# Filler matmuls on the tensor engine during the start-up phase, fed from a constant region of the probability ring

A Trainium2 kernel in raw Bass, reviewed for correctness before it was run.

## The reference

~~~python
import numpy as np
import jax
import jax.numpy as jnp
def _softmax(x, axis=-1):
    return jax.nn.softmax(x, axis=axis)
def _gelu(x):
    return jax.nn.gelu(x, approximate=True)
def _silu(x):
    return jax.nn.silu(x)
def _sigmoid(x):
    return jax.nn.sigmoid(x)
def _layernorm(x, axis=-1, eps=1e-05):
    m = jnp.mean(x, axis=axis, keepdims=True)
    v = jnp.var(x, axis=axis, keepdims=True)
    return (x - m) / jnp.sqrt(v + eps)
def _scatter_add(tgt, idx, src, axis=0):
    return tgt.at[idx].add(src)
def _segment_sum(src, seg, n):
    return jax.ops.segment_sum(src, seg, n)
kernel_name = 'mk_decoder_preln_d1_seqx_r8_279111'
def setup_inputs(seed: int=0):
    np.random.seed(seed)
    _w = jnp.asarray
    def _rec_inputs():
        import jax
        import jax.numpy as jnp
        _rk = jax.random.key(seed)
        x = 7.22e-05 + 1 * jax.random.normal(jax.random.fold_in(_rk, 1), (16, 100, 128), jnp.float32)
        _lenS = 100 - jax.random.randint(jax.random.fold_in(_rk, 7), (16,), 0, max(1, 100 // 4) + 1, jnp.int32)
        _lenS2 = 1444 - jax.random.randint(jax.random.fold_in(_rk, 8), (16,), 0, max(1, 1444 // 4) + 1, jnp.int32)
        _ctx_768P = jax.random.normal(jax.random.fold_in(_rk, 11), (16, 16, 96), jnp.float32)
        _ctx_768c = jax.random.dirichlet(jax.random.fold_in(_rk, 511), 0.3 * jnp.ones((16,), jnp.float32), (16, 1444))
        _ctx_768t = jnp.einsum('bsk,bkd->bsd', _ctx_768c, _ctx_768P)
        _ctx_768t = _ctx_768t * jax.lax.rsqrt(jnp.mean(jnp.square(_ctx_768t)) + 1e-12) * 0.953939
        ctx_768 = 2.09791e-05 + 1.00001 * (_ctx_768t + 0.3 * jax.random.normal(jax.random.fold_in(_rk, 611), (16, 1444, 96), jnp.float32))
        return (x, ctx_768)
    x, ctx_768 = _rec_inputs()
    def _L0_attn_setup():
        import jax, jax.numpy as jnp
        import numpy as np
        B, M, D = (4, 256, 128)
        def _rope_tables(m, d):
            i = jnp.arange(d // 2, dtype=jnp.float32)
            phi = jnp.power(10000.0, -2.0 * (i - 1.0) / d)
            pos = jnp.arange(m, dtype=jnp.float32)
            ang = pos[:, None] * phi[None, :]
            return (jnp.cos(ang), jnp.sin(ang))
        def _apply_rope(t, cos, sin):
            te = t[..., 0::2]
            to = t[..., 1::2]
            oe = te * cos + to * sin
            oo = -te * sin + to * cos
            return jnp.stack([oe, oo], axis=-1).reshape(t.shape)
        key = jax.random.key(seed)
        k1, k2, k3, k4 = jax.random.split(key, 4)
        x = jax.random.normal(k1, (B, M, D), dtype=jnp.float32)
        scale = 0.02
        wq = jax.random.normal(k2, (D, D), dtype=jnp.float32) * scale
        wk = jax.random.normal(k3, (D, D), dtype=jnp.float32) * scale
        wv = jax.random.normal(k4, (D, D), dtype=jnp.float32) * scale
        return {'x': x, 'wq': wq, 'wk': wk, 'wv': wv}
    _L0_attn_all = _L0_attn_setup()
    _L0_attn_in = {k: v for k, v in _L0_attn_all.items() if k in ('wq', 'wk', 'wv')}
    del _L0_attn_all
    def _L0_xattn_setup():
        import jax, jax.numpy as jnp
        import numpy as np
        HEADS = 16
        DIM_HEAD = 64
        key = jax.random.key(seed)
        ks = jax.random.split(key, 7)
        B, Nq, Dq = (4, 256, 128)
        Nk, Dc = (128, 96)
        inner = HEADS * DIM_HEAD
        sq = 1.0 / np.sqrt(Dq)
        sc = 1.0 / np.sqrt(Dc)
        si = 1.0 / np.sqrt(inner)
        return {'x': jax.random.normal(ks[0], (B, Nq, Dq), dtype=jnp.float32), 'context': jax.random.normal(ks[1], (B, Nk, Dc), dtype=jnp.float32), 'Wq': jax.random.normal(ks[2], (Dq, inner), dtype=jnp.float32) * sq, 'Wk': jax.random.normal(ks[3], (Dc, inner), dtype=jnp.float32) * sc, 'Wv': jax.random.normal(ks[4], (Dc, inner), dtype=jnp.float32) * sc, 'Wo': jax.random.normal(ks[5], (inner, Dq), dtype=jnp.float32) * si, 'bo': jax.random.normal(ks[6], (Dq,), dtype=jnp.float32) * 0.01}
    _L0_xattn_all = _L0_xattn_setup()
    _L0_xattn_in = {k: v for k, v in _L0_xattn_all.items() if k in ('Wq', 'Wk', 'Wv', 'Wo', 'bo')}
    del _L0_xattn_all
    def _L0_ffn_setup():
        import jax, jax.numpy as jnp
        import numpy as np
        B, S, D_IN, D_OUT = (16, 512, 128, 128)
        ACT_BITS = 8
        QB = float(2 ** (ACT_BITS - 1) - 1)
        key = jax.random.key(seed)
        k1, k2, k3 = jax.random.split(key, 3)
        x = jax.random.normal(k1, (B, S, D_IN), dtype=jnp.float32)
        ternary_weight = jax.random.randint(k2, (D_OUT, D_IN), 0, 3, dtype=jnp.int32)
        bias = jax.random.normal(k3, (D_OUT,), dtype=jnp.float32)
        act_scale = (jnp.max(jnp.abs(x)) / QB).astype(jnp.float32)
        return {'x': x, 'ternary_weight': ternary_weight, 'bias': bias, 'act_scale': act_scale}
    _L0_ffn_all = _L0_ffn_setup()
    _L0_ffn_in = {k: v for k, v in _L0_ffn_all.items() if k in ('ternary_weight', 'bias', 'act_scale')}
    del _L0_ffn_all
    return {'x': x, 'ctx_768': ctx_768, 'L0_attn_wq': _L0_attn_in['wq'], 'L0_attn_wk': _L0_attn_in['wk'], 'L0_attn_wv': _L0_attn_in['wv'], 'L0_xattn_Wq': _L0_xattn_in['Wq'], 'L0_xattn_Wk': _L0_xattn_in['Wk'], 'L0_xattn_Wv': _L0_xattn_in['Wv'], 'L0_xattn_Wo': _L0_xattn_in['Wo'], 'L0_xattn_bo': _L0_xattn_in['bo'], 'L0_ffn_ternary_weight': _L0_ffn_in['ternary_weight'], 'L0_ffn_bias': _L0_ffn_in['bias'], 'L0_ffn_act_scale': _L0_ffn_in['act_scale']}
def reference(x, ctx_768, L0_attn_wq, L0_attn_wk, L0_attn_wv, L0_xattn_Wq, L0_xattn_Wk, L0_xattn_Wv, L0_xattn_Wo, L0_xattn_bo, L0_ffn_ternary_weight, L0_ffn_bias, L0_ffn_act_scale):
    import jax
    import jax.numpy as jnp
    def _L0_attn_ref(x, wq, wk, wv):
        import jax, jax.numpy as jnp
        import numpy as np
        B, M, D = (4, 256, 128)
        def _rope_tables(m, d):
            i = jnp.arange(d // 2, dtype=jnp.float32)
            phi = jnp.power(10000.0, -2.0 * (i - 1.0) / d)
            pos = jnp.arange(m, dtype=jnp.float32)
            ang = pos[:, None] * phi[None, :]
            return (jnp.cos(ang), jnp.sin(ang))
        def _apply_rope(t, cos, sin):
            te = t[..., 0::2]
            to = t[..., 1::2]
            oe = te * cos + to * sin
            oo = -te * sin + to * cos
            return jnp.stack([oe, oo], axis=-1).reshape(t.shape)
        b, m, d = x.shape
        q = x @ wq.T
        k = x @ wk.T
        v = x @ wv.T
        cos, sin = _rope_tables(m, d)
        qr = _apply_rope(q, cos, sin)
        kr = _apply_rope(k, cos, sin)
        scores = jnp.einsum('bqd,bkd->bqk', qr, kr) / jnp.sqrt(jnp.float32(d))
        causal = jnp.tril(jnp.ones((m, m), dtype=bool))
        scores = jnp.where(causal[None, :, :], scores, jnp.finfo(scores.dtype).min)
        attn = jax.nn.softmax(scores, axis=-1)
        return jnp.einsum('bqk,bkd->bqd', attn, v)
    def _L0_xattn_ref(x, context, Wq, Wk, Wv, Wo, bo):
        import jax, jax.numpy as jnp
        import numpy as np
        HEADS = 16
        DIM_HEAD = 64
        B, Nq, _ = x.shape
        Nk = context.shape[1]
        h, dh = (HEADS, DIM_HEAD)
        q = (x @ Wq).reshape(B, Nq, h, dh)
        k = (context @ Wk).reshape(B, Nk, h, dh)
        v = (context @ Wv).reshape(B, Nk, h, dh)
        scale = 1.0 / jnp.sqrt(jnp.asarray(dh, dtype=x.dtype))
        scores = jnp.einsum('bqhd,bkhd->bhqk', q, k) * scale
        attn = jax.nn.softmax(scores, axis=-1)
        out = jnp.einsum('bhqk,bkhd->bqhd', attn, v).reshape(B, Nq, h * dh)
        return out @ Wo + bo
    def _L0_ffn_ref(x, ternary_weight, bias, act_scale):
        import jax, jax.numpy as jnp
        import numpy as np
        B, S, D_IN, D_OUT = (16, 512, 128, 128)
        ACT_BITS = 8
        QB = float(2 ** (ACT_BITS - 1) - 1)
        scale = jnp.maximum(act_scale, 1e-05)
        x_int = jnp.clip(jnp.round(x / scale), -QB, QB)
        x_dq = jnp.nan_to_num(x_int * scale, nan=0.0, posinf=10000.0, neginf=-10000.0)
        w = ternary_weight.astype(jnp.float32) - 1.0
        return jnp.einsum('bsi,oi->bso', x_dq, w) + bias
    x = x + _L0_attn_ref(_layernorm(x, axis=-1), L0_attn_wq, L0_attn_wk, L0_attn_wv)
    x = x + _L0_xattn_ref(_layernorm(x, axis=-1), ctx_768, L0_xattn_Wq, L0_xattn_Wk, L0_xattn_Wv, L0_xattn_Wo, L0_xattn_bo)
    x = x + _L0_ffn_ref(_layernorm(x, axis=-1), L0_ffn_ternary_weight, L0_ffn_bias, L0_ffn_act_scale)
    return x
_drawn_inputs = setup_inputs
def setup_inputs(seed=0):
    import zlib
    import numpy as np
    out = dict(_drawn_inputs(seed))
    spreads = {}
    factors = {'L0_attn_wq': 8.0, 'L0_attn_wk': 8.0, 'L0_xattn_bo': 4.075}
    for name, (base, spread) in spreads.items():
        noise = np.random.default_rng([zlib.crc32(name.encode()), seed]).standard_normal(out[name].shape)
        drawn = base * np.exp(spread * noise) if base else spread * noise
        out[name] = jnp.asarray(drawn.astype(out[name].dtype))
    for name, factor in factors.items():
        out[name] = (out[name] * factor).astype(out[name].dtype)
    return out
~~~

## The kernel before

This version passed the check below.

Parts that the change does not touch are left out, as marked.

~~~python
from contextlib import ExitStack
import concourse.bass as bass
from concourse import mybir
COPIES = [(0, 36, "hi"), (0, 28, "lo"), (0, 36, "hi"), (28, 8, "lo")]
LOW_AT = 64
def decoder_layer(nc, x_in, ctx_in, ctx_last_in, ctxT_in, wself_in, wqT_in, wkT_in, wvT_in, wo_in, bo_in,
                  tern_in, fbias_in, ascale_in, cos_in, sin_in, last_in, out):
    F32, F32R, I32 = mybir.dt.float32, mybir.dt.float32r, mybir.dt.int32
    ALU, ACT, AX = mybir.AluOpType, mybir.ActivationFunctionType, mybir.AxisListType
    B, S, D = x_in.shape
    NK, DC = ctx_in.shape[1:]
    DH, H, _ = wqT_in.shape
    T = B * S
    P = nc.NUM_PARTITIONS
    Q = H * S
    NCH = -(-NK // P)
    FULL = NK // P
    REST = NK - FULL * P
    ROWS = sum(keys for _, keys, _ in COPIES)
    NT = FULL * P + ROWS
    BLK = 4 * S
    PAIR = 2 * BLK
    NP = Q // PAIR
    STEPS = NP * NCH
    LAG = 2
    RING = 3
    QT = -(-Q // P)
    FIRST = -(-PAIR // P)
    PIECES = 3
    PW = 482
    PAT = [0, PW, NK - PW]
    QB = H // 4
    PARTS = 4
    EPS = 1e-5
    MAGIC = 1.5 * 2.0 ** 23
    QMAX = 127.0
    FLT_MAX = 3.4028234663852886e38
    LOOPED = B - 4
    assert STEPS % RING == 0 and STEPS % 2 == 0 and Q % PAIR == 0 and BLK <= 512
    assert sum(keys for _, keys, kind in COPIES if kind == "lo") == REST and ROWS <= P
    assert LOW_AT == sum(keys for _, keys, _ in COPIES[:2]) and COPIES[0][1] == COPIES[2][1] == REST
    with ExitStack() as stack:
        def sb(name, shape, dt=F32):
            return stack.enter_context(nc.sbuf_tensor(name, shape, dt))
        def two(name, shape, dt=F32):
            return [sb(f"{name}{i}", shape, dt) for i in range(2)]
        def sem(name):
            return stack.enter_context(nc.semaphore(name))
        X = sb("X", [S, B, D])
        M = sb("M", [D, H, DC])
        G = sb("G", [DC, H, D])
        wqT = sb("wqT", [DH, H, D])
        wkT = sb("wkT", [DH, H, DC])
        wvT = sb("wvT", [DH, H, DC])
        wo = sb("wo", [DH, H, D])
        ident = sb("ident", [P, P])
        wself = sb("wself", [D, 5, D])
        cosT = sb("cosT", [D, S])
        sinT = sb("sinT", [D, S])
        mask = sb("mask", [S, S])
        bo_bc = sb("bo_bc", [S, D])
        fb_bc = sb("fb_bc", [S, D])
        tern = sb("tern", [D, D], I32)
        wffn = sb("wffn", [D, D])
        scl = sb("scl", [S, 4])
        eps = sb("eps", [S, 1])
        minus_half = sb("minus_half", [S, 1])
        q_hi = two("q_hi", [DC + 1, Q], F32R)
        q_lo = two("q_lo", [DC, Q], F32R)
        cT_hi = two("cT_hi", [DC + 1, NCH * P], F32R)
        cT_lo = two("cT_lo", [DC, NCH * P], F32R)
        cN_hi = two("cN_hi", [P, NCH, DC + 2], F32R)
# ... lines 73 to 77 left out
        pr_hi = sb("pr_hi", [P, RING, PAIR], F32R)
        pr_lo = sb("pr_lo", [P, RING, PAIR], F32R)
        maxes = sb("maxes", [P, QT, PIECES])
        negmax = sb("negmax", [P, QT])
# ... lines 82 to 92 left out
        xnT = two("xnT", [D, S])
        rt = sb("rt", [D, 2, S])
        rt2 = sb("rt2", [D, 2, S])
        qk = two("qk", [D, 2, S])
        V = two("V", [S, D])
        sc = two("sc", [S, S])
        nsmax = two("nsmax", [S, 1])
        ssum = two("ssum", [S, 1])
        rT = sb("rT", [S, H])
        acc = sb("acc", [S, D])
        rsum = two("rsum", [S, 1])
        prT = two("prT", [S, S])
        x1 = two("x1", [S, D])
        xn2 = two("xn2", [S, D])
        x2T = two("x2T", [D, S])
        x2 = sb("x2", [S, D])
        x2b = sb("x2b", [S, D])
        xq = sb("xq", [S, D])
        xneg = sb("xneg", [S, D])
        xdT = sb("xdT", [D, S])
        result = two("result", [S, D])
        banks = stack.enter_context(nc.psum_tensor("banks", [P, 8, 512], F32))
        ST, OUT, MISC = 0, 4, 6
        block = stack.enter_context(nc.Block())
        x_in_s, x_rest_s = sem("x_in_s"), sem("x_rest_s")
        self_in_s = sem("self_in_s")
        last_in_s = sem("last_in_s")
        wqk_in_s, wvo_in_s = sem("wqk_in_s"), sem("wvo_in_s")
        ffn_in_s = sem("ffn_in_s")
        ctx_in_s = sem("ctx_in_s")
        row_a_in_s = sem("row_a_in_s")
        row_in_s = sem("row_in_s")
        sums_in_s = sem("sums_in_s")
        rrow_in_s = sem("rrow_in_s")
        out_s = sem("out_s")
        const_s = sem("const_s")
        mg_ready = sem("mg_ready")
        st_ready = sem("st_ready")
        pv_done = sem("pv_done")
        misc_ready = sem("misc_ready")
        max0_ready = sem("max0_ready")
        m_done, g_done = sem("m_done"), sem("g_done")
        hi_done, exp_done = sem("hi_done"), sem("exp_done")
        o_evac = sem("o_evac")
        qhi_done = sem("qhi_done")
        cThi_done, cNhi_done = sem("cThi_done"), sem("cNhi_done")
        sexp_done = sem("sexp_done")
        vchain = sem("vchain")
        lo_done = sem("lo_done")
        misc_free = sem("misc_free")
        max0_done = sem("max0_done")
        last_done = sem("last_done")
        negmax_a_done = sem("negmax_a_done")
        negmax_done, recip_done = sem("negmax_done"), sem("recip_done")
        rope_done, smax_done = sem("rope_done"), sem("smax_done")
        stats_done = [sem(f"stats{i}_done") for i in (1, 2, 3)]
        xn1_done, xn2_done, xd_done = sem("xn1_done"), sem("xn2_done"), sem("xd_done")
        wffn_done = sem("wffn_done")
        pchain = sem("pchain")
        cTlo_done, cNlo_done, on_done = sem("cTlo_done"), sem("cNlo_done"), sem("on_done")
        rstd_done = [sem(f"rstd{i}_done") for i in (1, 2, 3)]
        x1b_done, x2b_done = sem("x1b_done"), sem("x2b_done")
        def at_least(eng, s, value):
            if not isinstance(value, int) or value > 0:
                eng.wait_ge(s, value)
        SELF = ("T1", "QK", "V", "S", "PT", "AO", "T2")
        START = [("T1", 0), ("T1", 1), ("QK", 0), ("V", 0), ("QK", 1), ("V", 1), ("S", 0), ("S", 1),
                 ("PT", 0), ("PT", 1), ("AO", 0), ("T2", 0)] + [("q", j) for j in range(QB)] + [
                 ("AO", 1), ("T2", 1), ("negmax_a", 0)]
        NSTART = len(START)
        INPUT = {"QK": ("T1",), "V": ("T1",), "AO": ("PT",), "q": ("T2",), "F": ("T3",)}
        GBANKS = [OUT, OUT + 1, MISC, MISC + 1]
        BETWEEN = {0: ("q", 2), 1: ("q", 3), 2: ("AO", 1), 4: ("T2", 1)}
        MAXES = [0, 2, 1, 1, 1, 2, 2, 3, 2, 3, 2, 2, 1, 4, 2, 1, 2, 1, 2, 2, 3]
        MAX_END = len(MAXES)
        AT = {s: [] for s in range(STEPS)}
# ... lines 169 to 179 left out
        LATE = ("q", "y")
# ... lines 181 to 186 left out
        BATCH_0 = ("max_b", "negmax_b")
        for k in range(FIRST * PIECES, QT * PIECES):
            AT[(k - FIRST * PIECES) // 2].append(("max_b", k, 0))
        AT[(QT - FIRST) * PIECES // 2].append(("negmax_b", 0, 0))
        for items in AT.values():
            items.sort(key=lambda item: item[0] in LATE)
        TAIL = [("sums", 1), ("yh", 2), ("yh", 3), ("T3", 0), ("F", 0)]
        def present(b, away, what=None):
            if away == 0:
                return isinstance(b, int) and b == (0 if what in BATCH_0 else B - 1)
            return not isinstance(b, int) or 0 <= b + away < B
        def length(b):
            return sum(present(b, away, what) for items in AT.values() for what, _, away in items)
        FULLBODY = sum(away != 0 for items in AT.values() for _, _, away in items)
# ... lines 201 to 228 left out
        class Order:
            def __init__(self, eng, s, each):
                self.eng, self.s, self.each = eng, s, each
                self.count = 0
                self.at = 0
                self.looped = False
            def enter(self, b):
                if isinstance(b, int):
                    if b == LOOPED + 1:
                        self.count += LOOPED * self.each
                    else:
                        self.count += self.at
                    self.base = self.count
                else:
                    if not self.looped:
                        self.count += self.at
                        self.looped = True
                    elif self.at != self.each:
                        raise ValueError(f"a looped batch has {self.at} links")
                    self.base = self.count + (b - 1) * self.each
                self.at = 0
            def mark(self, ins):
# ... lines 251 to 258 left out
        def _(sp):
# ... lines 260 to 302 left out
            sp.dma_start(q_hi[0][DC:DC + 1, 0:FIRST * P].bitcast(F32),
                         negmaxT[0:FIRST, :].bitcast(F32)).then_inc(row_a_in_s, 16)
            def body(b, par):
                ahead = b + 2 if isinstance(b, int) else sp.snap(b + 2)
# ... lines 307 to 321 left out
        NCONST = 4 + 2 * 6
# ... lines 323 to 413 left out
        def _(act):
# ... lines 415 to 418 left out
            def high_N(n, par, part):
# ... lines 420 to 425 left out
                else:
                    nc.scalar.activation(last_hi[:, :], cN_raw[0:ROWS, FULL, :], ACT.Copy).then_inc(cNhi_done, 1)
            def high_q(n, par, j, use, bank):
                act.wait_ge(misc_ready, use + 1)
                nc.scalar.activation(q_hi[par][0:DC, j * BLK:(j + 1) * BLK], banks[0:DC, bank, 0:BLK],
                                     ACT.Copy).then_inc(qhi_done, 1)
            def evacuate(n, pair, y_use=None):
# ... lines 433 to 435 left out
                nc.scalar.activation(o_sb[:, pair * PAIR:(pair + 1) * PAIR].rearrange("p (a q) -> p a q", a=2),
                                     banks[0:DC + 1, OUT:OUT + 2, 0:BLK], ACT.Copy).then_inc(o_evac, 1)
            def g_bank(j):
                act.wait_ge(mg_ready, 5 + j)
# ... lines 440 to 460 left out
            def body(b, par):
                at = body_uses(b)
                for s in range(STEPS):
                    n = b * STEPS + s
                    pair = banks[:, ST + 2 * (s % 2):ST + 2 * (s % 2) + 2, 0:BLK]
                    act.wait_ge(st_ready, n + 1)
                    at_least(act, pv_done, n - RING + 1)
                    nc.scalar.activation(pr_hi[:, s % RING, :].rearrange("p (a q) -> p a q", a=2), pair, ACT.Exp,
                                         scale=float(DH) ** -0.5).then_inc(hi_done, 1)
                    nc.scalar.activation(pair, pair, ACT.Exp, scale=float(DH) ** -0.5).then_inc(exp_done, 1)
                    if s == LAG - 1 and present(b, -1):
                        evacuate(b - 1, NP - 1)
                    if s == NCH + LAG - 1:
                        evacuate(b, 0, use_of(b, "y") if present(b, -1) else None)
                    for what, j, away, use, bank in at[s]:
                        if what == "q":
                            high_q(b + 1, 1 - par, j, use, bank)
                    if present(b, 1) and 3 <= s < 3 + PARTS:
                        high_N(b + 1, 1 - par, s - 3)
                    if s == 6 and present(b, 2):
                        self_exp(b + 2, par)
            batches(act, body)
            evacuate(B - 1, NP - 1)
        @block.vector
        def _(dve):
# ... lines 486 to 495 left out
            def row(n):
                return X[:, bass.ds(n, 1), :].rearrange("p a d -> p (a d)")
            def consume(n, par, what, j, use, bank):
                dve.wait_ge(misc_ready, use + 1)
                here = banks[:, bank, :]
                if what == "q":
                    dve.wait_ge(qhi_done, n * QB + j + 1)
# ... lines 503 to 505 left out
                elif what == "max":
# ... lines 507 to 509 left out
                    if j == QT * PIECES - 1:
                        dve.wait_ge(misc_free, use + 1)
                        nc.vector.tensor_reduce(negmax[:, :], maxes[:, :, :], AX.X, ALU.max,
                                                negate=True).then_inc(negmax_done, 1)
                elif what == "max_b":
                    t, p = divmod(j, PIECES)
                    nc.vector.tensor_reduce(maxes[:, t, p:p + 1], here[:, 0:PW], AX.X,
                                            ALU.max).then_inc(misc_free, 1)
                    if j == QT * PIECES - 1:
                        dve.wait_ge(misc_free, use + 1)
                        nc.vector.tensor_reduce(negmax[:, FIRST:QT], maxes[:, FIRST:QT, :], AX.X, ALU.max,
                                                negate=True).then_inc(negmax_done, 1)
                elif what == "negmax_a":
                    nc.vector.tensor_copy(negmaxT[0:FIRST, :], here[0:FIRST, 0:P]).then_inc(misc_free, 1)
                elif what == "negmax_b":
                    dve.wait_ge(row_a_in_s, 16)
                    nc.vector.tensor_copy(negmaxT[0:QT - FIRST, :], here[0:QT - FIRST, 0:P]).then_inc(misc_free, 1)
                elif what == "negmax":
                    at_least(dve, row_in_s, n * 32)
                    nc.vector.tensor_copy(negmaxT[:, :], here[0:QT, 0:P]).then_inc(misc_free, 1)
                elif what == "T1":
                    nc.vector.tensor_copy(xnT[par][:, :], here[:, 0:S]).then_inc(misc_free, 1)
                elif what == "QK":
                    v = here[:, 0:4 * S].rearrange("p (a m s) -> p a m s", a=2, m=2)
                    at_least(dve, rope_done, n)
# ... lines 535 to 544 left out
                elif what == "S":
# ... lines 546 to 548 left out
                    nc.vector.tensor_reduce(nsmax[par][:, :], sc[par][:, :], AX.X, ALU.max,
                                            negate=True).then_inc(smax_done, 1)
                elif what == "PT":
                    nc.vector.tensor_copy(prT[par][:, :], here[0:S, 0:S]).then_inc(misc_free, 1)
# ... lines 553 to 585 left out
                elif what == "F":
                    dve.wait_ge(x2b_done, n + 1)
                    at_least(dve, out_s, n * 16)
                    nc.vector.tensor_tensor(result[par][:, :], here[0:S, 0:D], x2b[:, :], ALU.add).then_inc(misc_free, 1)
            def quantize(part):
                if part == 0:
                    order.wait()
                    link(nc.vector.tensor_scalar(xneg[:, :], xq[:, :], scl[:, 3:4], 0.0, ALU.mult, ALU.min))
                    link(nc.vector.tensor_scalar(xq[:, :], xq[:, :], scl[:, 3:4], 0.0, ALU.mult, ALU.max))
                elif part == 1:
                    link(nc.vector.scalar_tensor_tensor(out=xq[:, :], in0=xq[:, :], scalar=QMAX, in1=xneg[:, :],
                                                        op0=ALU.min, op1=ALU.add))
                    link(nc.vector.tensor_scalar(xq[:, :], xq[:, :], -QMAX, MAGIC, ALU.max, ALU.add))
                else:
                    nc.vector.tensor_scalar(xq[:, :], xq[:, :], MAGIC, scl[:, 2:3], ALU.subtract,
                                            ALU.mult).then_inc(xd_done, 1)
            def high_T(n, par, half):
                if half == 0:
                    dve.wait_ge(ctx_in_s, (n + 1) * 48)
                    at_least(dve, st_ready, (n - 1) * STEPS)
                keys = slice(half * NT // 2, (half + 1) * NT // 2)
                nc.vector.tensor_copy(cT_hi[par][0:DC, keys], cT_raw[:, keys]).then_inc(cThi_done, 1)
            def last_chunk(n, par):
                dve.wait_ge(cNhi_done, n + 1)
                nc.vector.scalar_tensor_tensor(out=cN_hi[par][0:ROWS, FULL, 0:DC], in0=last_hi[:, :].bitcast(F32),
                                               scalar=last[0:ROWS, 0:1], in1=cN_raw[0:ROWS, FULL, :],
                                               op0=ALU.mult, op1=ALU.add).then_inc(last_done, 1)
            def normalize3(n):
                dve.wait_ge(rstd_done[2], n + 1)
                order.mark(nc.vector.tensor_scalar(xq[:, :], x2[:, :], mv3[:, 0:1], rs3[:, :], ALU.subtract, ALU.mult))
            def start(what, n):
                k = START.index((what, n))
                if what == "q":
                    consume(0, 0, what, n, k, MISC + k % 2)
                else:
                    consume(n, n, what, 0, k, MISC + k % 2)
            dve.wait_ge(x_in_s, 16)
            for n in (0, 1):
                if n:
                    dve.wait_ge(rstd_done[0], 1)
                    dve.wait_ge(xn1_done, 1)
                stats(st1, X[:, n, :])
                order.wait()
                aggregate(0, st1, mv1)
                normalized(0, n, xn1[n][:, :], X[:, n, :], mv1, rs1, xn1_done)
            for what, n in START[:2]:
                start(what, n)
            dve.wait_ge(self_in_s, 16 * 3)
            for what, n in START[2:8]:
                start(what, n)
            dve.wait_ge(const_s, NCONST // 2 + 2)
            high_T(0, 0, 0)
            high_T(0, 0, 1)
            for what, n in START[8:10]:
                start(what, n)
            order.wait()
            start("AO", 0)
            order.wait()
            aggregate(1, st2, mv2)
            normalized(1, 0, xn2[0][:, :], x1[0][:, :], mv2, rs2, xn2_done)
            for use in (("T2", 0), ("q", 0), ("q", 1)):
                start(*use)
            for t in range(FIRST):
                dve.wait_ge(max0_ready, t + 1)
                nc.vector.tensor_reduce(maxes[:, t, 0:1], banks[:, PIECES * (t % 2):PIECES * (t % 2) + PIECES, 0:PW],
                                        AX.XY, ALU.max).then_inc(max0_done, 1)
                if t in BETWEEN:
                    start(*BETWEEN[t])
                    if BETWEEN[t] == ("AO", 1):
                        order.wait()
                        dve.wait_ge(xn2_done, 1)
                        aggregate(1, st2, mv2)
                elif t == 5:
                    last_chunk(0, 0)
                elif t == 3:
                    normalized(1, 1, xn2[1][:, :], x1[1][:, :], mv2, rs2, xn2_done)
            dve.wait_ge(max0_done, FIRST)
            nc.vector.tensor_scalar(negmax[:, 0:FIRST], maxes[:, 0:FIRST, 0], -1.0, None,
                                    ALU.mult).then_inc(negmax_a_done, 1)
            start("negmax_a", 0)
# ... lines 666 to 673 left out
            def body(b, par):
                at = body_uses(b)
                order.enter(b)
                for s in range(STEPS):
                    n = b * STEPS + s
                    whats = [what for what, *_ in at[s]]
                    if s == 0 and present(b, 1):
                        high_T(b + 1, 1 - par, 0)
                        high_T(b + 1, 1 - par, 1)
# ... lines 683 to 689 left out
                    if present(b, -1):
                        if s == 15:
                            normalize3(b - 1)
                        if 16 <= s <= 18:
                            quantize(s - 16)
                    for what, j, away, use, bank in at[s]:
                        if what not in LATE:
                            consume(b + away, par if away % 2 == 0 else 1 - par, what, j, use, bank)
                    y_before = s > 0 and "y" in [what for what, *_ in at[s - 1]]
                    if s == 0 or "AO" in whats or y_before:
                        order.wait()
# ... lines 701 to 703 left out
                    if chunk(s) < FULL:
                        low, rows = pr_lo, slice(0, P)
                    else:
                        low, rows = pr_hi, slice(LOW_AT, LOW_AT + REST)
                    slot = ST + 2 * (s % 2)
                    nc.vector.tensor_tensor(low[rows, s % RING, :].rearrange("p (a q) -> p a q", a=2),
                                            banks[rows, slot:slot + 2, 0:BLK],
                                            pr_hi[rows, s % RING, :].bitcast(F32).rearrange("p (a q) -> p a q", a=2),
                                            ALU.subtract).then_inc(lo_done, 1)
                    if s == 10 and present(b, 1):
                        last_chunk(b + 1, 1 - par)
                    if s == 0 and present(b, 2):
                        aggregate(0, st1, mv1)
                    if "AO" in whats:
                        aggregate(1, st2, mv2)
                    if y_before:
                        aggregate(2, st3, mv3)
                    if s == 3 and present(b, -1):
                        dve.wait_ge(sums_in_s, b * 16)
                        nc.vector.reciprocal(rsums[:, :], sums[:, :]).then_inc(recip_done, 1)
                    for what, j, away, use, bank in at[s]:
                        if what in LATE:
                            consume(b + away, par if away % 2 == 0 else 1 - par, what, j, use, bank)
            batches(dve, body)
            order.enter(B)
            for k, (what, j) in enumerate(TAIL):
# ... lines 730 to 735 left out
                consume(B - 1, 1, what, j, base(B) + k, MISC + (base(B) + k) % 2)
        @block.tensor
        def _(pe):
            def fill(n, par, what, j, use, bank, behind):
                if behind in INPUT.get(what, ()):
                    pe.wait_ge(misc_free, use)
                else:
                    at_least(pe, misc_free, use - 1)
                here = banks[:, bank, :]
                if what == "q":
                    for i in range(4):
                        h = 4 * j + i
                        mm = nc.tensor.matmul(here[0:DC, i * S:(i + 1) * S], M[:, h, :], x2T[par][:, :],
                                              start=True, stop=True)
                elif what == "max":
                    t, p = divmod(j, PIECES)
                    if j == 0:
                        pe.wait_ge(cThi_done, 2 * (n + 1))
                    bank_of = [(qtile(i) + P - 1) // BLK for i in range(QT)]
                    if p == 0 and (t == 0 or bank_of[t] > bank_of[t - 1]):
                        pe.wait_ge(qhi_done, n * QB + bank_of[t] + 1)
                    mm = nc.tensor.matmul(here[:, 0:PW], q_hi[par][0:DC, qtile(t):qtile(t) + P],
                                          cT_hi[par][0:DC, PAT[p]:PAT[p] + PW], start=True, stop=True)
                elif what == "max_b":
                    t, p = divmod(j, PIECES)
                    mm = nc.tensor.matmul(here[:, 0:PW], q_hi[par][0:DC, qtile(t):qtile(t) + P],
                                          cT_hi[par][0:DC, PAT[p]:PAT[p] + PW], start=True, stop=True)
                elif what == "negmax_a":
                    pe.wait_ge(negmax_a_done, 1)
                    mm = nc.tensor.transpose(here[0:FIRST, 0:P], negmax[:, 0:FIRST], ident[:, :])
                elif what == "negmax_b":
                    pe.wait_ge(negmax_done, 1)
                    mm = nc.tensor.transpose(here[0:QT - FIRST, 0:P], negmax[:, FIRST:QT], ident[:, :])
                elif what == "negmax":
                    pe.wait_ge(negmax_done, n + 1)
                    mm = nc.tensor.transpose(here[0:QT, 0:P], negmax[:, :], ident[:, :])
                elif what == "T1":
                    pe.wait_ge(xn1_done, n + 1)
                    mm = nc.tensor.transpose(here[:, 0:S], xn1[par][:, :], ident[0:S, 0:S])
                elif what == "QK":
                    for m in range(4):
                        mm = nc.tensor.matmul(here[:, m * S:(m + 1) * S], wself[:, m, :], xnT[par][:, :],
                                              start=True, stop=True)
                elif what == "V":
                    mm = nc.tensor.matmul(here[0:S, 0:D], xnT[par][:, :], wself[:, 4, :], start=True, stop=True)
                elif what == "S":
                    pe.wait_ge(rope_done, n + 1)
                    mm = nc.tensor.matmul(here[0:S, 0:S], qk[par][:, 0, :], qk[par][:, 1, :], start=True, stop=True)
                elif what == "PT":
                    pe.wait_ge(sexp_done, n + 1)
                    mm = nc.tensor.transpose(here[0:S, 0:S], sc[par][:, :], ident[0:S, 0:S])
                elif what == "AO":
                    mm = nc.tensor.matmul(here[0:S, 0:D], prT[par][:, :], V[par][:, :], start=True, stop=True)
                elif what == "T2":
                    pe.wait_ge(xn2_done, n + 1)
                    mm = nc.tensor.transpose(here[:, 0:S], xn2[par][:, :], ident[0:S, 0:S])
                elif what == "y":
                    pe.wait_ge(on_done, n + 1)
                    for h in range(H):
                        mm = nc.tensor.matmul(here[0:S, 0:D], o_sb[0:DC, h * S:(h + 1) * S], G[:, h, :],
                                              start=(h == 0), stop=(h == H - 1))
                elif what == "sums":
                    pe.wait_ge(o_evac, n * NP + j + 1)
                    for i in range(H // NP):
                        q0 = (j * H // NP + i) * S
                        mm = nc.tensor.matmul(here[0:S, i:i + 1], o_sb[DC:DC + 1, q0:q0 + S],
                                              cT_hi[par][DC:DC + 1, 0:1].bitcast(F32), start=True, stop=True)
                elif what == "yh":
                    for i in range(4):
                        h = 4 * j + i
                        mm = nc.tensor.matmul(here[0:S, i * D:(i + 1) * D], o_sb[0:DC, h * S:(h + 1) * S], G[:, h, :],
                                              start=True, stop=True)
                elif what == "T3":
                    pe.wait_ge(xd_done, n + 1)
                    mm = nc.tensor.transpose(here[:, 0:S], xq[:, :], ident[0:S, 0:S])
                elif what == "F":
                    if isinstance(n, int):
                        pe.wait_ge(wffn_done, 1)
                    mm = nc.tensor.matmul(here[0:S, 0:D], xdT[:, :], wffn[:, :], start=True, stop=True)
                mm.then_inc(misc_ready, 1)
            def start(what, n):
                k = START.index((what, n))
                behind = START[k - 1][0] if k else None
                if what == "q":
                    fill(0, 0, what, n, k, MISC + k % 2, behind)
                else:
                    fill(n, n, what, 0, k, MISC + k % 2, behind)
            def m_bank(j):
                for i in range(4):
                    mm = nc.tensor.matmul(banks[:, j, i * DC:(i + 1) * DC], wqT[:, 4 * j + i, :],
                                          wkT[:, 4 * j + i, :], start=True, stop=True)
                mm.then_inc(mg_ready, 1)
            def g_bank(j):
                if j == 0:
                    pe.wait_ge(wvo_in_s, 32)
                if j == 2:
                    pe.wait_ge(misc_free, NSTART - 1)
                for i in range(4):
                    mm = nc.tensor.matmul(banks[0:DC, GBANKS[j], i * D:(i + 1) * D], wvT[:, 4 * j + i, :],
                                          wo[:, 4 * j + i, :], start=True, stop=True)
                mm.then_inc(mg_ready, 1)
            pe.wait_ge(const_s, 4)
            start("T1", 0)
            start("T1", 1)
            pe.wait_ge(self_in_s, 16 * 3)
            for what, n in START[2:6]:
                start(what, n)
            pe.wait_ge(wqk_in_s, 32)
            m_bank(0)
            for j, what in enumerate(("S", "PT")):
                start(what, 0)
                start(what, 1)
                m_bank(j + 1)
            start("AO", 0)
            m_bank(3)
            start("T2", 0)
            pe.wait_ge(m_done, 4)
            start("q", 0)
            g_bank(0)
            start("q", 1)
            pe.wait_ge(cThi_done, 2)
            for t in range(FIRST):
                pe.wait_ge(qhi_done, (qtile(t) + P - 1) // BLK + 1)
                at_least(pe, max0_done, t - 1)
                for p in range(PIECES):
                    mm = nc.tensor.matmul(banks[:, PIECES * (t % 2) + p, 0:PW], q_hi[0][0:DC, qtile(t):qtile(t) + P],
                                          cT_hi[0][0:DC, PAT[p]:PAT[p] + PW], start=True, stop=True)
                mm.then_inc(max0_ready, 1)
                if t == 0:
                    g_bank(1)
                    pe.wait_ge(g_done, 2)
                if t in BETWEEN:
                    start(*BETWEEN[t])
                elif t >= FIRST - 2:
                    g_bank(t - FIRST + 4)
            pe.wait_ge(g_done, 4)
            start("negmax_a", 0)
            pe.wait_ge(max0_done, FIRST)
            pe.wait_ge(const_s, NCONST)
            def scores(b, par, s, i):
                pair, c = s // NCH, chunk(s)
                if s == 0 and i == 0:
                    if isinstance(b, int) and b == 0:
                        pe.wait_ge(row_a_in_s, 16)
                    else:
                        pe.wait_ge(row_in_s, (b + 1) * 32)
                    pe.wait_ge(cTlo_done, b + 1)
                if s == NCH and i == 0 and isinstance(b, int) and b == 0:
                    pe.wait_ge(row_in_s, 32)
                if i == 0:
                    at_least(pe, lo_done, b * STEPS + s - 1)
                keys = slice(c * P, (c + 1) * P)
                terms = [(cT_hi[par][0:DC + 1, keys], q_hi[par][0:DC + 1, :]),
                         (cT_hi[par][0:DC, keys], q_lo[par][:, :]),
                         (cT_lo[par][:, keys], q_hi[par][0:DC, :])]
                k, q = terms[i]
                for a in range(2):
                    q0 = pair * PAIR + a * BLK
                    mm = nc.tensor.matmul(banks[:, ST + 2 * (s % 2) + a, 0:BLK], k, q[:, q0:q0 + BLK],
                                          start=(i == 0), stop=(i == 2))
                if i == 2:
                    mm.then_inc(st_ready, 1)
            def values(b, par, s, i):
                pair, c = s // NCH, chunk(s)
                if c == FULL:
                    if i == 0:
                        if s == 0:
                            pe.wait_ge(last_done, b + 1)
                        at_least(pe, o_evac, b * NP + pair)
                        pe.wait_ge(lo_done, b * STEPS + s + 1)
                        for a in range(2):
                            mm = nc.tensor.matmul(banks[0:DC + 1, OUT + a, 0:BLK], cN_hi[par][:, c, 0:DC + 1],
                                                  pr_hi[:, s % RING, a * BLK:(a + 1) * BLK], start=True, stop=False)
                        mm.then_inc(pv_done, 1)
                    return
                if s == 1 and i == 0:
                    pe.wait_ge(cNhi_done, b + 1)
                    pe.wait_ge(cNlo_done, b + 1)
# ... lines 914 to 918 left out
                terms = [(cN_hi[par][:, c, 0:DC + 1], pr_hi, DC + 1), (cN_lo[par][:, c, :], pr_hi, DC),
                         (cN_hi[par][:, c, 0:DC + 1], pr_lo, DC + 1)]
                k, e, m = terms[i]
                for a in range(2):
                    mm = nc.tensor.matmul(banks[0:m, OUT + a, 0:BLK], k, e[:, r, a * BLK:(a + 1) * BLK],
                                          start=False, stop=(s % NCH == NCH - 1 and i == 2))
                if i == 2:
                    mm.then_inc(pv_done, 1)
            def body(b, par):
                at = body_uses(b)
                behind = None
                for s in range(STEPS):
                    slots = 6
                    for i in range(6):
# ... lines 933 to 936 left out
                        elif present(b, -1):
                            values(b - 1, 1 - par, STEPS + s - LAG, i - 3)
                        for what, j, away, use, bank in at[s][i * len(at[s]) // slots:(i + 1) * len(at[s]) // slots]:
                            fill(b + away, par if away % 2 == 0 else 1 - par, what, j, use, bank, behind)
                            behind = what
            batches(pe, body)
# ... lines 943 to 947 left out
def kernel(x, ctx_768, L0_attn_wq, L0_attn_wk, L0_attn_wv, L0_xattn_Wq, L0_xattn_Wk, L0_xattn_Wv,
# ... lines 949 to 952 left out
    B, S, D = x.shape
    NK, DC = ctx_768.shape[1:]
    DH = 64
    H = L0_xattn_Wq.shape[1] // DH
    P = 128
# ... lines 958 to 986 left out
    for name, a in named.items():
        a = np.ascontiguousarray(a)
        arrays["in_" + name] = a
        args.append(nc.dram_tensor("in_" + name, a.shape, mybir.dt.from_np(a.dtype), kind="ExternalInput").ap())
    args.append(nc.dram_tensor("out", (B, S, D), mybir.dt.float32, kind="ExternalOutput").ap())
# ... lines 992 to 995 left out
~~~

## The change

The start-up phase leaves the tensor engine waiting on input DMAs and on short Vector and Scalar steps, so its clock gate drops back to half rate. The change adds dummy 128×128 by 512 float32r matmuls, issued by `idle`, at the places where the engine would wait. Their operand is slot 0 of `pr_lo`, set to 1.0 by a Vector memset before the main loop needs it, and a new semaphore `busy_s` announces it. Their results go to PSUM banks whose contents are not wanted, chosen per phase: `OUT + 1` early, `OUT` among the first maxima, `ST` just before the loop.

~~~diff
--- before.py
+++ after.py
@@ -32,8 +32,9 @@
     QB = H // 4
     PARTS = 4
     EPS = 1e-5
     MAGIC = 1.5 * 2.0 ** 23
+    IDLE = 640
     QMAX = 127.0
     FLT_MAX = 3.4028234663852886e38
     LOOPED = B - 4
     assert STEPS % RING == 0 and STEPS % 2 == 0 and Q % PAIR == 0 and BLK <= 512
@@ -125,8 +126,9 @@
         sums_in_s = sem("sums_in_s")
         rrow_in_s = sem("rrow_in_s")
         out_s = sem("out_s")
         const_s = sem("const_s")
+        busy_s = sem("busy_s")
         mg_ready = sem("mg_ready")
         st_ready = sem("st_ready")
         pv_done = sem("pv_done")
         misc_ready = sem("misc_ready")
@@ -618,8 +620,9 @@
                 if what == "q":
                     consume(0, 0, what, n, k, MISC + k % 2)
                 else:
                     consume(n, n, what, 0, k, MISC + k % 2)
+            nc.vector.memset(pr_lo[:, 0, 0:IDLE].bitcast(F32), 1.0).then_inc(busy_s, 1)
             dve.wait_ge(x_in_s, 16)
             for n in (0, 1):
                 if n:
                     dve.wait_ge(rstd_done[0], 1)
@@ -833,23 +836,38 @@
                 for i in range(4):
                     mm = nc.tensor.matmul(banks[0:DC, GBANKS[j], i * D:(i + 1) * D], wvT[:, 4 * j + i, :],
                                           wo[:, 4 * j + i, :], start=True, stop=True)
                 mm.then_inc(mg_ready, 1)
+            def idle(count, bank=OUT + 1):
+                for _ in range(count):
+                    nc.tensor.matmul(banks[:, bank, 0:IDLE - P], pr_lo[:, 0, 0:P], pr_lo[:, 0, P:IDLE],
+                                     start=True, stop=True)
+            pe.wait_ge(busy_s, 1)
+            idle(9)
             pe.wait_ge(const_s, 4)
             start("T1", 0)
+            idle(5)
             start("T1", 1)
+            idle(2)
             pe.wait_ge(self_in_s, 16 * 3)
-            for what, n in START[2:6]:
-                start(what, n)
+            start("QK", 0)
+            start("V", 0)
+            idle(2)
+            start("QK", 1)
+            start("V", 1)
+            idle(2)
             pe.wait_ge(wqk_in_s, 32)
             m_bank(0)
             for j, what in enumerate(("S", "PT")):
                 start(what, 0)
                 start(what, 1)
                 m_bank(j + 1)
+                idle(2)
             start("AO", 0)
             m_bank(3)
+            idle(6)
             start("T2", 0)
+            idle(2)
             pe.wait_ge(m_done, 4)
             start("q", 0)
             g_bank(0)
             start("q", 1)
@@ -867,11 +885,14 @@
                 if t in BETWEEN:
                     start(*BETWEEN[t])
                 elif t >= FIRST - 2:
                     g_bank(t - FIRST + 4)
+                if t >= 1 and t < FIRST - 2:
+                    idle(3, OUT)
             pe.wait_ge(g_done, 4)
             start("negmax_a", 0)
             pe.wait_ge(max0_done, FIRST)
+            idle(12, ST)
             pe.wait_ge(const_s, NCONST)
             def scores(b, par, s, i):
                 pair, c = s // NCH, chunk(s)
                 if s == 0 and i == 0:
~~~

## The check

The check is the build for the chip, then a run in the instruction-level simulator with its race detector on. The run must end, and the outputs must be finite and agree with the reference within bounds. The ways it can end:

A. it passes
B. a data race: two accesses to the same memory (SBUF, PSUM or DRAM) that nothing orders, a PSUM bank conflict among them
C. a semaphore race: a wait that different increments can meet, or an increment or clear that is not ordered with a wait and can change what the wait sees
D. deadlock or hang: instructions wait on each other for ever, whether the build finds the cycle, the simulator stops, or the run times out
E. NaN or inf turns up in an output or on the way
F. wrong values: finite, but they differ from the reference by more than the check allows
G. a read of memory that was never written or still holds another tile's data, or an access out of bounds
H. the build refuses the kernel: no space, an operand or instruction that the hardware rules do not allow, or a check of the builder such as low-precision accumulation
I. the chip stops the program with an error

## The review, before the run

Numbers used: S=100, NK=1444, Q=1600, PAIR=800, FIRST=7, PIECES=3, PW=482, STEPS=24, RING=3. PSUM has ST=0 (banks 0–3), OUT=4 (4, 5) and MISC=6 (6, 7).

**Operand.** `memset(pr_lo[:, 0, 0:IDLE].bitcast(F32), 1.0)` covers all 128 partitions and columns 0–639 of 800. `idle` reads columns 0–127 and 128–639, so nothing unwritten is read. `pe.wait_ge(busy_s, 1)` orders the first read. The memset is the first Vector instruction visible and waits for nothing, so there is no cycle. `busy_s` has one increment and one wait.

**Reuse of `pr_lo`.** The loop writes slot 0 only after scores that the PE issues behind all fillers. `st_ready`, then the exponentials on ACT, order that write after the fillers' reads. Safe.

**Shape and dtype.** The output is 512 fp32, exactly one bank, with `start=True, stop=True`. Writing float32r storage through an F32 view already occurs in the DMA into `q_hi`. A builder objection to the memset form is possible but unlikely.

**Early fillers, bank 5.** All calls with the default bank stand before `pe.wait_ge(m_done, 4)`. Until then `m_bank` uses banks 0–3 and the START items use 6 and 7. `g_bank(1)` and the maxima reach bank 5 later on the same engine. Safe.

**`idle(12, ST)`, bank 0.** It follows `pe.wait_ge(max0_done, FIRST)`, so every maximum has been read. `m_done` covers the earlier readers. The first `scores` matmul overwrites the bank with `start=True`. Safe.

**`idle(3, OUT)` in the maxima loop, bank 4.** This place deserves the least trust. It runs for t = 1, 2, 3, 4.

`g_bank(0)` also used bank 4, and `pe.wait_ge(g_done, 2)` at t=0 closes that use. The maxima themselves write `banks[:, PIECES * (t % 2) + p, 0:PW]`: banks 0, 1, 2 for even t and **3, 4, 5 for odd t**. Bank 4 is therefore the middle piece of every odd tile.

- **t=1.** The PE writes 3, 4, 5 and raises `max0_ready` to 2. It then issues `start("q", 3)`, which is use 15 and waits only for `misc_free >= 14`. DVE reaches that count after consuming q1, before its first maximum. The fillers then overwrite bank 4. DVE's `tensor_reduce` over `banks[:, 3:6, 0:PW]` waits only for `max0_ready >= 2`. Nothing makes the PE wait for `max0_done >= 2` before the fillers.
- **t=2.** `at_least(pe, max0_done, t - 1)` guarantees only tile 0. The fillers write bank 4 while tile 1 may still be being read.
- **t=3.** It is not in `BETWEEN` and has no g bank, so the fillers come directly behind the tile's own matmuls into bank 4. The only wait for DVE's reductions is `max0_done >= 2`, and the read of tile 3 needs to be finished.
- **t=4.** The wait is `max0_done >= 3`, which does not cover tile 3's read. `start("T2", 1)` waits on `misc_free` and `xn2_done`, and the latter's `normalized` call comes after DVE's tile 3 reduction, so this trip may be ordered.

So a PE write and a DVE read of the same columns, bank and quadrants are unordered. The Trainium skill's PSUM page says such an overlap raises a collision on the chip and that colliding reads return wrong data.

**Numerics.** The filler result is 128.0 per element. A maximum inflated to 128 only shifts the softmax by about e^-16 after the 1/8 scale. The outputs could still agree with the reference, so a value comparison might miss this. The race detector should not.

A bank in the half not used by the current and previous tile does not exist in 0–5, because consecutive tiles cover all six. A filler there needs a wait on `max0_done` first.

Chances: A 4, B 88, C 1, D 1, E 1, F 2, G 1, H 2, I 0.

Forecast: B

## The result

The version failed with a data race.

~~~text
PsumBankConflict: PSUM bank conflict (core 0): DVE READ(banks) and the earlier PE WRITE(banks) both use PSUM bank 4, partitions 0-31, and nothing orders them: the earlier instruction is PE instruction #99 and engine DVE is only synchronized with PE instructions through #92. Two engines may not access one 2048-byte PSUM bank within the same 32-partition quadrant at the same time, reads included and whether or not their bytes overlap (here partitions 0-127 on PE and 0-127 on DVE): the bank is one single-ported RAM per partition and the hardware does not arbitrate. On trn2 the NEFF runs to completion and NRT reports TRAINIUM_NC_ERROR_TYPE_PSUM_COLLISION (NRT_EXEC_COMPLETED_WITH_ERR, code 1004), a colliding read can return corrupted data and a colliding Activation or DVE write is mostly dropped; measured for every pairing of a PE write, an Activation read or write and a DVE read or write in one block, clean across quadrants and across banks. Order the two with a semaphore wait, or put them on different banks. (neuron-cc's scheduler fences such pairs, in a pass concourse does not run; Tile serializes the accesses to each PSUM bank.)
Prior Instruction I-3521 :  PE Matmult out=[dt.float32@banks_set+2048:[[4096, 128], [1, 512]]] in=[dt.float32r@pr_lo_set+128:[[2400, 128], [1, 512]], dt.float32r@pr_lo_set:[[2400, 128], [1, 128]]] start_tensor_calc=True stop_tensor_calc=True tile_size=(128, 128) tile_position=(0, 0) 
Current Instruction I-1436 : DVE TensorReduce wait:S[max0_ready]>=2 out=[dt.float32@maxes_set+3:[[39, 128], [1, 1]]] in=[dt.float32@banks_set+1536:[[4096, 128], [512, 3], [1, 482]]] op=AluOpType.max axis=AxisListType.XY  update:S[max0_done]++1
~~~

## The repair

A later version passed the same check. Against the failing version:

~~~diff
--- before.py
+++ after.py
@@ -880,20 +880,18 @@
                                           cT_hi[0][0:DC, PAT[p]:PAT[p] + PW], start=True, stop=True)
                 mm.then_inc(max0_ready, 1)
                 if t == 0:
                     g_bank(1)
                     pe.wait_ge(g_done, 2)
                 if t in BETWEEN:
                     start(*BETWEEN[t])
                 elif t >= FIRST - 2:
                     g_bank(t - FIRST + 4)
-                if t >= 1 and t < FIRST - 2:
-                    idle(3, OUT)
             pe.wait_ge(g_done, 4)
             start("negmax_a", 0)
             pe.wait_ge(max0_done, FIRST)
             idle(12, ST)
             pe.wait_ge(const_s, NCONST)
             def scores(b, par, s, i):
                 pair, c = s // NCH, chunk(s)
                 if s == 0 and i == 0:
                     if isinstance(b, int) and b == 0:
~~~

## Why

**The fault.** Two added lines cause it: `if t >= 1 and t < FIRST - 2:` and `idle(3, OUT)`. They put filler matmuls into bank 4 (`OUT = 4`) inside the loop over the first maxima. That loop writes `banks[:, PIECES * (t % 2) + p, 0:PW]`, which is banks 0–2 for even t and 3–5 for odd t. Bank 4 therefore holds the middle piece of every odd tile until DVE has reduced it.

**Placing the message.** The DVE instruction is the reduction of trip t = 1. It waits for `max0_ready>=2`, writes `maxes_set+3` (t · PIECES = 3), and reads three banks from `banks_set+1536`, which is bank 3. The PE write at `banks_set+2048` is bank 4, and its operands lie in `pr_lo`, so it is a filler.

The trip follows from counting each matmul or transpose call as one PE instruction:

- Through `start("T2", 0)` and its `idle(2)` there are 66.
- q0, `g_bank(0)` and q1 bring 78.
- Trip t = 0 adds three maxima, `g_bank(1)` and q2, which gives 89.
- The maxima of t = 1 are 90–92, q3 is 93–96, and the fillers are 97–99.

So #92 is the matmul that raises `max0_ready` to 2, and #99 is the third filler of the same trip. The count meets both numbers in the message.

**Why nothing orders them.** DVE's wait covers PE only through #92. In the other direction, the PE at t = 1 has waited for `max0_done` at `t - 1` = 0, which is no wait at all. `start("q", 3)` is use 15 and waits for `misc_free` 14. DVE reaches 14 when it has consumed q1, before its first maximum. The PE can therefore run on into bank 4 before DVE reads tile 1, and the message calls the PE write the earlier one. The filler covers columns 0–511 and the reduction reads 0–481, so the scores themselves are overwritten; more than bank sharing is involved.

By the same reading, t = 2 and t = 3 are open too. Trip 2 has `max0_done >= 1`, and its AO waits only for `misc_free` 15. Trip 3 has `max0_done >= 2`, directly behind its own maxima. The run shows only t = 1.

**The repair.** It deletes exactly those two lines. After that the PE writes bank 4 in trips 1 to 6 only with the maxima. Those wait `at_least(pe, max0_done, t - 1)`: tile 3 waits for the read of tile 1, and tile 5 for the read of tile 3. The `g_bank` calls at t = 5 and 6 go to `MISC` and `MISC + 1`. This is a cure, since the unordered write no longer exists.

The memset, `busy_s`, the early fillers in bank 5 and `idle(12, ST)` all remain in the version that passes, so they play no part. `idle(12, ST)` shows the guarded form: it stands after `pe.wait_ge(max0_done, FIRST)`. Keeping the fillers of trips 1 and 3 behind a wait for `max0_done` at t + 1, and those of trips 2 and 4 behind `max0_done` at t, would also order them (not run; trip 4 may already be ordered through `xn2_done`, which rests on lines left out).

**Not settled.** The evidence does not show whether the outputs would have left the bounds, or what the removed fillers would have gained in speed.

## On a chip

Yes, it could do harm. The filler can replace tile scores with its own sums before DVE reads them, which follows from the code; where the two accesses coincide, the Trainium skill's PSUM page states that the hardware neither arbitrates nor stalls, that the run ends with status 1004, and that colliding reads mostly get wrong data. Whether the final outputs would be visibly wrong is not shown, because an inflated row maximum may cancel in the softmax.

## The review in hindsight

The review named the fault and chose the right letter. The deciding step was evaluating the bank expression for both parities, "banks 0, 1, 2 for even t and **3, 4, 5 for odd t**", where the name `OUT` suggests a bank the maxima do not use.

It then closed the orderings one by one for t = 1: `misc_free >= 14` is met before DVE's first maximum, and DVE's own wait reaches only `max0_ready >= 2`. The message reports DVE's wait `max0_ready>=2` and a filler of the same trip as the unordered write. The two places it cleared on bank grounds, bank 5 early and bank 0 behind `max0_done`, remain in the version that passed.

Its numerics remark, that the shift might leave the outputs within bounds, was not tested by any run.

## What to carry to other kernels

When filler or warm-up work is added to a loop, evaluate the bank index of the loop's real work for every parity and compare the numbers; a bank's symbolic name says nothing about who borrows it in that phase. A result nobody reads is still a PSUM write, so it needs the same wait on the bank's last reader as any other write. In a double-buffered loop, the wait at the top of a trip covers an older tile, so it does not free the bank of the tile just issued.
